# A change to a kernel

A Trainium2 kernel in raw Bass. Each change is traced through the code before it is run; then its result is given, and at the end why.

## The inputs

From the reference program:

~~~python
kernel_name = 'mk_flamingo_gated_d4_seqx_r8_8bc4fb'
~~~

The reference program's inputs, by name, type and shape:

~~~text
x: float32 [16, 128, 256]
ctx_2048: float32 [16, 128, 256]
g_xattn: float32 [4]
g_ffn: float32 [4]
L0_xattn_ssm_kernel: float32 [16, 256]
L0_xattn_D: float32 [16]
L0_ffn_router_w: float32 [64, 256]
L0_ffn_gate_up_proj: float32 [64, 128, 256]
L0_ffn_down_proj: float32 [64, 256, 64]
L0_ffn_shared_gate_w: float32 [64, 256]
L0_ffn_shared_up_w: float32 [64, 256]
L0_ffn_shared_down_w: float32 [256, 64]
L0_ffn_shared_expert_gate_w: float32 [1, 256]
L1_xattn_Wq: float32 [256, 256]
L1_xattn_Wk: float32 [256, 256]
L1_xattn_Wv: float32 [256, 256]
L1_ffn_router_w: float32 [256, 8]
L1_ffn_w1: float32 [8, 256, 1024]
L1_ffn_w2: float32 [8, 512, 256]
L1_ffn_w_gate: float32 [256, 1024]
L1_ffn_w_up: float32 [256, 1024]
L1_ffn_w_down: float32 [1024, 256]
L2_xattn_Wq: float32 [256, 256]
L2_xattn_bq: float32 [256]
L2_xattn_Wkv: float32 [256, 512]
L2_xattn_bkv: float32 [512]
L2_xattn_Wp: float32 [256, 256]
L2_xattn_bp: float32 [256]
L2_ffn_W1: float32 [1024, 256]
L2_ffn_b1: float32 [1024]
L2_ffn_W2: float32 [256, 1024]
L2_ffn_b2: float32 [256]
L2_ffn_s_act1: float32 [1]
L2_ffn_s_act2: float32 [1]
L3_ffn_w1: float32 [1024, 256]
L3_ffn_w2: float32 [256, 1024]
~~~

## The kernel

This version passes the check below. Parts that the changes do not touch are left out, as marked.

~~~python
from contextlib import ExitStack, contextmanager
import numpy as np
import concourse.bass as bass
from concourse import mybir
F32 = mybir.dt.float32
F16 = mybir.dt.float16
BF16 = mybir.dt.bfloat16
ALU = mybir.AluOpType
ACT = mybir.ActivationFunctionType
AXX = mybir.AxisListType.X
P = 128
NB = 16
D = 256
KT = D // P
T = NB * P
# ... lines 16 to 18 left out
def make_shared(nc, ctx, g_xattn, g_ffn):
    sh = Shared()
    def sb(n, shape, dt=F32):
        return ctx.enter_context(nc.sbuf_tensor(n, shape, dt))
    sh.X = sb("X", [P, NB, D])
    sh.H = sb("H", [P, NB, D])
    sh.gates = sb("gates", [P, 8])
    graw = sb("graw", [P, 8])
    sh.eps = sb("eps", [P, 1])
    sh.stats = sb("row_stats", [P, NB, 6])
    sh.mv = sb("row_mv", [P, NB, 2])
    sh.ident = sb("ident", [P, P])
    sh.ident16 = sb("ident16", [P, P], BF16)
    sh.identh = sb("identh", [P, P], F16)
    s_load = sh.s_load = nc.alloc_semaphore(name="setup_load")
    s_ident = nc.alloc_semaphore(name="setup_ident")
    s_set = sh.s_set = nc.alloc_semaphore(name="setup_set")
    with nc.Block() as block:
        @block.sync
        def _(sp):
            sp.dma_start(graw[:, 0:4], g_xattn.partition_broadcast(P)).then_inc(s_load, 16)
            sp.dma_start(graw[:, 4:8], g_ffn.partition_broadcast(P)).then_inc(s_load, 16)
        @block.gpsimd
        def _(pool):
            nc.gpsimd.memset(sh.eps[:, :], EPS).then_inc(s_set, 1)
            nc.gpsimd.memset(sh.ident[:, :], 0.0).then_inc(s_set, 1)
            pool.wait_ge(s_set, 2)
            nc.gpsimd.affine_select(out=sh.ident[:, :], in_=sh.ident[:, :], compare_op=ALU.not_equal, fill=1.0,
                                    base=0, pattern=[[-1, P]], channel_multiplier=1).then_inc(s_ident, 1)
        @block.vector
        def _(dve):
            dve.wait_ge(s_ident, 1)
            nc.vector.tensor_copy(sh.ident16[:, :], sh.ident[:, :])
            nc.vector.tensor_copy(sh.identh[:, :], sh.ident[:, :])
    sh.graw = graw
    return sh
def make_gates(nc, sh, act):
    act.wait_ge(sh.s_load, 32)
    for i in range(2):
        nc.scalar.activation(sh.gates[:, i::2], sh.graw[:, 4 * i:4 * i + 4], ACT.Tanh).then_inc(sh.s_set, 1)
class Layernorm:
    def __init__(self, nc, ctx, sh, name):
        self.nc, self.sh = nc, sh
        self.s_stats, self.s_mv, self.s_std, self.s_rstd, self.s_norm = (
            nc.alloc_semaphore(name=f"{name}_{x}") for x in ("stats", "mv", "std", "rstd", "norm"))
        self.stats = ctx.enter_context(nc.sbuf_tensor(name + "_stats", [P, NB, 6], F32))
        self.mv = ctx.enter_context(nc.sbuf_tensor(name + "_mv", [P, NB, 2], F32))
        self.std = ctx.enter_context(nc.sbuf_tensor(name + "_std", [P, NB], F32))
        self.rstd = ctx.enter_context(nc.sbuf_tensor(name + "_rstd", [P, NB], F32))
# ... lines 68 to 96 left out
def long_convolution(nc, sh, x, ctx_flip, ctxT_flip, ssm_pad, ssm_D):
# ... lines 98 to 110 left out
    with ExitStack() as ctx:
        def sb(n, shape, dt=F32):
            return ctx.enter_context(nc.sbuf_tensor("conv_" + n, shape, dt))
        def sem(n):
            return nc.alloc_semaphore(name="conv_" + n)
# ... lines 116 to 131 left out
        rows = nc.dram_tensor("conv_rows", [4, NB, P, D], F16, kind="Internal").ap()
        gate = sh.gates[:, 0:1]
# ... lines 134 to 147 left out
        with nc.Block() as block:
            @block.sync
            def _(sp):
# ... lines 151 to 171 left out
                sp.dma_start(dvals[:, :], ssm_D.partition_broadcast(P)).then_inc(s_dvals, 16)
# ... lines 173 to 184 left out
            def _(act):
# ... lines 186 to 208 left out
                def copy(k):
# ... lines 210 to 213 left out
                    nc.scalar.activation(Sc[:, (n - 1) % 2, :, :], S[:, k % NS, :, 0:W], ACT.Copy).then_inc(s_c, 1)
# ... lines 215 to 233 left out
            def _(pool):
# ... lines 235 to 245 left out
                for k in range(GROUPS):
                    if by_pool[k]:
                        n = counted(k)
                        pool.wait_ge(s_c, n)
# ... lines 250 to 256 left out
            def _(dve):
# ... lines 258 to 264 left out
                def scales(c):
                    dve.wait_ge(s_std, c + 1)
                    nc.vector.reciprocal(rstd[:, quarter(c)], std[:, quarter(c)]).then_inc(s_rstd, 1)
                    dve.wait_ge(s_rstd, c + 1)
                    nc.vector.scalar_tensor_tensor(out=shift[:, quarter(c)], in0=mv[:, quarter(c), 0], scalar=-1.0, in1=rstd[:, quarter(c)],
                                                   op0=ALU.mult, op1=ALU.mult).then_inc(s_shift, 1)
# ... lines 271 to 312 left out
            def _(pe):
                def scores(k):
# ... lines 315 to 317 left out
                    if k >= NS:
                        pe.wait_ge(s_c if by_pool[k - NS] else s_Ad, counted(k - NS))
# ... lines 320 to 351 left out
class Transposed:
    PAIRS = NB // 2
    def __init__(self, nc, ctx, sh, name, norm=None):
        self.nc, self.sh, self.norm = nc, sh, norm
        self.s_hi, self.s_lo, self.s_T, self.s_even, self.s_odd = (
            nc.alloc_semaphore(name=f"{name}_{n}") for n in ("hi", "lo", "T", "even", "odd"))
        self.parts = ctx.enter_context(nc.sbuf_tensor(name + "_parts", [P, 2, 2, 2, D], F16))
        self.TP = ctx.enter_context(nc.psum_tensor(name + "_TP", [P, 2, 2, 8 * P], F16))
# ... lines 360 to 373 left out
        nc, sh = self.nc, self.sh
# ... lines 375 to 390 left out
        nc, sh = self.nc, self.sh
# ... lines 392 to 425 left out
class NormTransposed:
# ... lines 427 to 430 left out
    def __init__(self, nc, ctx, sh, name):
        self.nc, self.sh = nc, sh
        self.s_stats, self.s_mv, self.s_std, self.s_rstd, self.s_shift, self.s_norm, self.s_T, self.s_hi, self.s_lo = (
            nc.alloc_semaphore(name=f"{name}_{x}") for x in ("stats", "mv", "std", "rstd", "shift", "norm", "T", "hi", "lo"))
        self.stats = ctx.enter_context(nc.sbuf_tensor(name + "_stats", [P, NB, 6], F32))
        self.mv = ctx.enter_context(nc.sbuf_tensor(name + "_mv", [P, NB, 2], F32))
        self.std, self.rstd, self.shift = (ctx.enter_context(nc.sbuf_tensor(f"{name}_{x}", [P, NB], F32)) for x in ("std", "rstd", "shift"))
# ... lines 438 to 444 left out
    def vector(self, dve):
        nc, sh = self.nc, self.sh
# ... lines 447 to 452 left out
        def scales(c):
            q = self.quarter(c)
            dve.wait_ge(self.s_std, c + 1)
            nc.vector.reciprocal(self.rstd[:, q], self.std[:, q]).then_inc(self.s_rstd, 1)
            dve.wait_ge(self.s_rstd, c + 1)
            nc.vector.scalar_tensor_tensor(out=self.shift[:, q], in0=self.mv[:, q, 0], scalar=-1.0, in1=self.rstd[:, q],
                                           op0=ALU.mult, op1=ALU.mult).then_inc(self.s_shift, 1)
# ... lines 460 to 473 left out
        nc, sh = self.nc, self.sh
# ... lines 475 to 517 left out
        def _(sp):
            for step in steps:
                step.sync(sp)
        @block.scalar
        def _(act):
            for step in steps:
                step.scalar(act)
        @block.vector
        def _(dve):
            for step in steps:
                step.vector(dve)
        @block.tensor
        def _(pe):
            for step in steps:
                step.tensor(pe)
PRODUCTS = ((0, 0), (0, 1), (1, 0))
class MoE:
    def __init__(self, experts, top, tiles, rows, chunk):
        self.experts, self.top, self.tiles, self.rows, self.chunk = experts, top, tiles, rows, chunk
# ... lines 537 to 539 left out
class ExpertWeights:
    FIRST = 3
    def __init__(self, nc, ctx, sh, m, w, name):
        self.nc, self.sh, self.m, self.w = nc, sh, m, w
        self.n = m.tiles // m.chunk
        self.s_load = [nc.alloc_semaphore(name=f"{name}_load{i}") for i in range(self.n)]
        self.s_hi, self.s_lo = (nc.alloc_semaphore(name=f"{name}_{x}") for x in ("hi", "lo"))
        sh.W = ctx.enter_context(nc.sbuf_tensor(name, [P, m.tiles + 2 * m.chunk, 2, TW], F16))
# ... lines 548 to 553 left out
    def sync(self, sp):
        C = self.m.chunk * TW
        for i in range(self.n):
            sp.dma_start(self.source(i), self.w[:, i * C:(i + 1) * C]).then_inc(self.s_load[i], 16)
    def landed(self, sp):
        for s_load in self.s_load:
            sp.wait_ge(s_load, 16)
    def scalar(self, act):
        for i in range(self.FIRST):
            act.wait_ge(self.s_load[i], 16)
# ... lines 564 to 575 left out
def route(nc, sh, m, hT, load, router, weights_T, name):
# ... lines 577 to 579 left out
    with ExitStack() as ctx:
        def sb(n, shape, dt=F32):
            return ctx.enter_context(nc.sbuf_tensor(f"{name}_{n}", shape, dt))
        def sem(n):
            return nc.alloc_semaphore(name=f"{name}_{n}")
# ... lines 585 to 601 left out
        s_load, s_hi, s_lo, s_L, s_d, s_e, s_comb, s_CT, s_ct, s_out, s_Lc = map(sem, (
            "load", "hi", "lo", "L", "chain", "exp", "comb", "CT", "ct", "out", "Lc"))
        with nc.Block() as block:
            @block.sync
            def _(sp):
                sp.dma_start(rw[:, :, :], router).then_inc(s_load, 16)
# ... lines 608 to 613 left out
            def _(act):
                hT.scalar(act)
                act.wait_ge(s_load, 16)
# ... lines 617 to 646 left out
                def chained(ins):
                    done[0] += 1
                    ins.then_inc(s_d, 1)
                    dve.wait_ge(s_d, done[0])
# ... lines 651 to 683 left out
def experts(nc, sh, m, load, weights_T, gate, name):
    CT = 512
    NC = T // CT
    NF = m.tiles
    uses = ((NF + 1) // 2, NF // 2)
    with ExitStack() as ctx:
        def sb(n, shape, dt=F32):
            return ctx.enter_context(nc.sbuf_tensor(f"{name}_{n}", shape, dt))
        def sems2(n):
            return [nc.alloc_semaphore(name=f"{name}_{n}{u}") for u in range(2)]
# ... lines 694 to 703 left out
        s_res = nc.alloc_semaphore(name=name + "_res")
        s_zero = nc.alloc_semaphore(name=name + "_zero")
        READY = load.FIRST * m.chunk
        s_whi, s_wlo = (nc.alloc_semaphore(name=f"{name}_{x}") for x in ("whi", "wlo"))
# ... lines 708 to 723 left out
        with nc.Block() as block:
# ... lines 725 to 734 left out
            def _(act):
# ... lines 736 to 745 left out
                def split(f):
                    act.wait_ge(s_wlo, f - 2 * m.chunk + 1)
                    nc.scalar.activation(sh.W[:, f, 0, :], load.tile(f), ACT.Copy).then_inc(s_whi, 1)
# ... lines 749 to 752 left out
            def _(dve):
# ... lines 754 to 770 left out
                def split(f):
                    dve.wait_ge(s_whi, f - READY + 1)
                    nc.vector.tensor_tensor(sh.W[:, f, 1, :], load.tile(f), sh.W[:, f, 0, :], ALU.subtract).then_inc(s_wlo, 1)
# ... lines 774 to 785 left out
            def _(pe):
# ... lines 787 to 807 left out
                def chunk(c, weights):
# ... lines 809 to 814 left out
                    with pe.Fori(0, NI) as i:
                        weights(i * 2 + 3)
# ... lines 817 to 820 left out
                    weights(NF)
# ... lines 822 to 830 left out
class LoadSplit:
    def __init__(self, nc, ctx, items, name):
        self.nc, self.items = nc, items
        self.s_load = [nc.alloc_semaphore(name=f"{name}_load{i}") for i in range(len(items))]
        self.s_hi = nc.alloc_semaphore(name=name + "_hi")
        self.stages = [ctx.enter_context(nc.sbuf_tensor(f"{name}_stage{i}", [P, src.shape[1]], F32)) for i, (_, src) in enumerate(items)]
    def sync(self, sp):
        for s_load, stage, (_, src) in zip(self.s_load, self.stages, self.items):
            sp.dma_start(stage[:, :], src).then_inc(s_load, 16)
    def scalar(self, act):
        for s_load, stage, (dst, _) in zip(self.s_load, self.stages, self.items):
            act.wait_ge(s_load, 16)
            self.nc.scalar.activation(dst[:, 0, :], stage[:, :], ACT.Copy).then_inc(self.s_hi, 1)
    def vector(self, dve):
        for i, (stage, (dst, _)) in enumerate(zip(self.stages, self.items)):
            dve.wait_ge(self.s_hi, i + 1)
# ... lines 847 to 853 stand in the diff
    NG = NH // GH
    HALF = NG // 2
    NR = 4
    QT = 4
# ... lines 858 to 860 left out
    with ExitStack() as ctx:
        def sb(n, shape, dt=F32, where=ctx):
            return where.enter_context(nc.sbuf_tensor("rms_" + n, shape, dt))
        def sem(n):
            return nc.alloc_semaphore(name="rms_" + n)
# ... lines 866 to 870 left out
        nothing = sb("nothing", [P, clear.shape[1]], F16)
# ... lines 872 to 886 left out
        with ExitStack() as inner:
# ... lines 888 to 898 left out
            with ExitStack() as head:
                turned = NormTransposed(nc, head, sh, "rms_hT")
                with nc.Block() as block:
                    @block.sync
                    def _(sp):
                        sp.dma_start(fq[:, :, :].rearrange("p k n -> p (k n)"), weights["q"]).then_inc(s_fq, 16)
                        sp.dma_start(fkv[:, :, :].rearrange("p k n -> p (k n)"), weights["kv"]).then_inc(s_fkv, 16)
                        src = ctxT.rearrange("p (k n) -> p k n", k=KT)
                        for c in range(QUARTERS):
                            sp.dma_start(fc[:, :, c * CQ:(c + 1) * CQ], src[:, :, c * CQ:(c + 1) * CQ]).then_inc(s_fc[c], 16)
# ... lines 909 to 918 left out
                    def _(act):
                        turned.scalar(act)
                    @block.vector
                    def _(dve):
                        turned.vector(dve)
                    @block.tensor
                    def _(pe):
                        turned.tensor(pe)
# ... lines 927 to 930 left out
            with nc.Block() as block:
                @block.sync
                def _(sp):
                    n = clear.shape[0] // P
                    sp.wait_ge(s_zero, 1)
                    for i in range(n):
                        sp.dma_start(clear[i * P:(i + 1) * P, :], nothing[:, :]).then_inc(s_clear, 16)
                    sp.wait_ge(s_clear, 16 * n)
# ... lines 939 to 1023 left out
        S = ctx.enter_context(nc.psum_tensor("rms_S", [P, 2, 2, HALF, P], F32))
        O = ctx.enter_context(nc.psum_tensor("rms_O", [P, 2, HALF, P], F32))
        B = ctx.enter_context(nc.psum_tensor("rms_B", [P, HALF, GH, SLOT], F32))
        s_TQ, s_TK, s_qT, s_kT, s_S, s_E, s_O, s_oT, s_B, s_inv, s_on, s_res = map(sem, (
# ... lines 1028 to 1037 stand in the diff
                    values_staged(t)
            @block.tensor
            def _(pe):
                def turn(t, st, done):
# ... lines 1042 to 1129 left out
            def _(dve):
# ... lines 1131 to 1141 left out
                def output(t, half):
# ... lines 1143 to 1151 left out
                    nc.vector.scalar_tensor_tensor(out=xs, in0=on[:, half, :, :].rearrange("p h d -> p (h d)"), scalar=gate, in1=xs,
                                                   op0=ALU.mult, op1=ALU.add).then_inc(s_res, 1)
                def next_statistics(t):
                    dve.wait_ge(s_res, 2 * t + 2)
                    nc.vector.bn_stats(sh.stats[:, t, :], sh.X[:, t, :]).then_inc(s_stats, 1)
# ... lines 1157 to 1162 stand in the diff
                        output(t - 1, 1)
                    evacuate(t, 0)
                    if t + 1 < NB:
                        keys(t + 1)
                    output(t, 0)
                    evacuate(t, 1)
                    if t >= 2:
# ... lines 1170 to 1175 stand in the diff
                next_moments(NB - 1)
MAGIC = 1.5 * 2.0 ** 23
SLOT_TILE = 256
SLOT_TILES = 2 * T // SLOT_TILE + 7
def sparse_mixture(nc, sh, w, router, xs_rows, ys_rows, gate, name):
# ... lines 1181 to 1186 left out
    with ExitStack() as ctx:
        def sb(n, shape, dt=F32):
            return ctx.enter_context(nc.sbuf_tensor(f"{name}_{n}", shape, dt))
        def sem(n):
            return nc.alloc_semaphore(name=f"{name}_{n}")
# ... lines 1192 to 1212 left out
        before = sb("before", [P, NE, NE])
# ... lines 1214 to 1254 left out
        with nc.Block() as block:
            @block.sync
            def _(sp):
# ... lines 1258 to 1260 left out
                def load(s):
                    if s >= 3:
                        sp.wait_ge(s_U, FIRST + (s - 3) * 2 + 2)
                    sp.dma_start_transpose(xs[:, s % 3, :, :], xs_rows[s * SLOT_TILE:(s + 1) * SLOT_TILE, :]).then_inc(s_xs[s % 3], 16)
# ... lines 1265 to 1344 left out
            def _(dve):
# ... lines 1346 to 1407 left out
                def weights():
# ... lines 1409 to 1419 left out
                def output(c):
                    x = sh.X[:, 4 * c:4 * c + 4, :]
                    nc.vector.scalar_tensor_tensor(out=x, in0=O[:, :, :], scalar=gate, in1=x, op0=ALU.mult, op1=ALU.add).then_inc(s_res, 1)
# ... lines 1423 to 1593 left out
class TokensTransposed:
    def __init__(self, nc, ctx, sh, name, ints, ready):
        self.nc, self.sh, self.ints, self.ready = nc, sh, ints, ready
        self.s_T, self.s_read = (nc.alloc_semaphore(name=f"{name}_{n}") for n in ("T", "read"))
        self.TP = ctx.enter_context(nc.psum_tensor(name + "_TP", [P, 2, 4, P], F32))
# ... lines 1599 to 1605 left out
    def tensor(self, pe):
        pe.wait_ge(self.ready, 1)
        with pe.Fori(0, NB // 4) as four:
            for i in range(4):
                t = four * 4 + i
                pe.wait_ge(self.s_read, t + 1)
                for k in range(KT):
# ... lines 1613 to 1648 stand in the diff
    def start(self, dve):
        self.chained = chain_on(dve, self.s_c)
    def magnitudes(self, dve, i):
        if i == 0:
            dve.wait_ge(self.s_load, 96)
        self.nc.vector.tensor_reduce(out=self.am[:, i:i + 1], in_=(self.f1, self.f2)[i][:, :], axis=AXX, op=ALU.max,
                                     apply_absolute_value=True).then_inc(self.s_am, 1)
    def scales(self, dve, gate):
        nc, chained, c, sa, rsa, sw = self.nc, self.chained, self.c, self.sa, self.rsa, self.sw
        chained(nc.vector.reciprocal(rsa[:, :], sa[:, :]))
        dve.wait_ge(self.s_amx, 1)
        chained(nc.vector.tensor_scalar(sw[:, :], self.amx[:, :], 1.0 / 7.0, None, ALU.mult))
        chained(nc.vector.reciprocal(self.rsw[:, :], sw[:, :]))
        chained(nc.vector.tensor_tensor(c[:, 0:2], sa[:, :], sw[:, :], ALU.mult))
        chained(nc.vector.reciprocal(c[:, 2:4], c[:, 0:2]))
        chained(nc.vector.tensor_tensor(c[:, 4:5], c[:, 0:1], rsa[:, 1:2], ALU.mult))
        chained(nc.vector.tensor_tensor(c[:, 5:6], c[:, 1:2], gate, ALU.mult))
    def hidden_bias(self, dve):
        nc, chained, c, b = self.nc, self.chained, self.c, self.b1
        chained(nc.vector.tensor_scalar(b[:, :], b[:, :], c[:, 2:3], MAGIC, ALU.mult, ALU.add))
        chained(nc.vector.tensor_scalar(b[:, :], b[:, :], MAGIC, 2.0 ** 31 - 1, ALU.subtract, ALU.min))
        chained(nc.vector.tensor_scalar(b[:, :], b[:, :], -2.0 ** 31, c[:, 0:1], ALU.max, ALU.mult))
        chained(nc.vector.tensor_scalar(b[:, :], b[:, :], self.rsa[:, 1:2], None, ALU.mult))
    def output_bias(self, dve):
# ... lines 1673 to 1686 stand in the diff
    NG = NH // GH
    LN255 = float(np.log(255.0))
    with ExitStack() as ctx:
        def sb(n, shape, dt=F32, where=ctx):
            return where.enter_context(nc.sbuf_tensor("qa_" + n, shape, dt))
        def sem(n):
            return nc.alloc_semaphore(name="qa_" + n)
# ... lines 1694 to 1699 left out
        with ExitStack() as inner:
            cf = sb("cf", [P, KT, T], F32, inner)
            cT = sb("cT", [P, 2, KT, T], F16, inner)
            wqf, wkf, wvf, wpf = (sb(x, [P, KT * D], F32, inner) for x in ("wqf", "wkf", "wvf", "wpf"))
            wq, wk, wv = (sb(x, [P, 2, KT * D], F16, inner) for x in ("wq", "wk", "wv"))
            rows = sb("rows", [1, 2, D], F32, inner)
            rows16 = sb("rows16", [1, 2, 2, D], F16, inner)
            ones = sb("ones", [1, P], F16, inner)
            bp = sb("bp", [P, D], F32, inner)
            bv = sb("bv", [P, KT], F32, inner)
            std, rstd, shift = (sb(x, [P, NB], F32, inner) for x in ("std", "rstd", "shift"))
            sk, rk, rq = (sb(x, [P, NB, NH], F32, inner) for x in ("sk", "rk", "rq"))
            Z = sb("Z", [P, 3, 2 * D], F32, inner)
            stack = sb("stack", [P, NB, NH, SLOT], F16, inner)
# ... lines 1714 to 1720 stand in the diff
            VP = inner.enter_context(nc.psum_tensor("qa_VP", [P, 2, 512], F32))
            TR = inner.enter_context(nc.psum_tensor("qa_TR", [P, 2, 8, P], F16))
            s_c = [sem(f"c{c}") for c in range(Q)]
            (s_wk, s_wv, s_wq, s_wp, s_b, s_chi, s_clo, s_wkhi, s_wvhi, s_wqhi, s_wklo, s_wvlo, s_wqlo, s_ones, s_rhi, s_rlo, s_bp,
# ... lines 1725 to 1743 left out
            def of_pair(scales, p):
                return scales[:, 2 * p:2 * p + 2, :].rearrange("p t h -> p (t h)")
            wide = [P, 2 * NH, HD]
            with nc.Block() as block:
                @block.sync
                def _(sp):
                    cols = a["ctxT"].rearrange("p (k n) -> p k n", k=KT)
                    sp.dma_start(wkf[:, :], a["qa_wk"]).then_inc(s_wk, 16)
                    sp.dma_start(cf[:, :, columns(0)], cols[:, :, columns(0)]).then_inc(s_c[0], 16)
                    sp.dma_start(rows[:, 0, :], a["qa_bq"].partition_broadcast(1)).then_inc(s_b, 16)
                    sp.dma_start(rows[:, 1, :], a["qa_bk"].partition_broadcast(1)).then_inc(s_b, 16)
                    for c in range(1, Q):
                        sp.dma_start(cf[:, :, columns(c)], cols[:, :, columns(c)]).then_inc(s_c[c], 16)
# ... lines 1757 to 1759 left out
                    sp.dma_start(bp[:, :], a["qa_bp"].partition_broadcast(P)).then_inc(s_wp, 16)
                    sp.dma_start(wpf[:, :], a["qa_wp"]).then_inc(s_wp, 16)
                    next_weights.load(sp)
                @block.gpsimd
                def _(pool):
# ... lines 1765 to 1778 left out
                    pool.wait_ge(s_b, 32)
                    nc.gpsimd.tensor_copy(rows16[:, 0, :, :], rows[:, :, :]).then_inc(s_rhi, 1)
                    pool.wait_ge(s_rhi, 1)
                    nc.gpsimd.tensor_tensor(rows16[:, 1, :, :], rows[:, :, :], rows16[:, 0, :, :], ALU.subtract).then_inc(s_rlo, 1)
                    for c in range(Q):
                        context_low(c)
                    weights_low(wv, wvf, s_wvhi, s_wvlo)
# ... lines 1786 to 1792 stand in the diff
                        nc.gpsimd.tensor_tensor(sh.X[:, t, :], sh.X[:, t, :], bp[:, :], ALU.add).then_inc(s_x, 1)
                    for p in range(PAIRS):
                        pool.wait_ge(s_qi, p + 1)
                        nc.gpsimd.tensor_copy(slots(p, 1), slots(p, 0)).then_inc(s_qdup, 1)
# ... lines 1797 to 1887 left out
                def _(act):
# ... lines 1889 to 1891 left out
                    def context_high(c):
                        act.wait_ge(s_c[c], 16)
# ... lines 1894 to 1944 left out
                def _(dve):
                    chained = chain_on(dve, s_chain)
                    def scales(c):
                        dve.wait_ge(s_std, c + 1)
                        nc.vector.reciprocal(rstd[:, quarter(c)], std[:, quarter(c)]).then_inc(s_rstd, 1)
                        dve.wait_ge(s_rstd, c + 1)
                        nc.vector.scalar_tensor_tensor(out=shift[:, quarter(c)], in0=sh.mv[:, quarter(c), 0], scalar=-1.0, in1=rstd[:, quarter(c)],
                                                       op0=ALU.mult, op1=ALU.mult).then_inc(s_shift, 1)
# ... lines 1953 to 1955 left out
                    def divided(p, scales_, inverse, floor, freed):
# ... lines 1957 to 1963 left out
                    def keys(p):
# ... lines 1965 to 1967 left out
                        divided(p, sk, rk, 1e-8, s_evk)
# ... lines 1969 to 1971 left out
                    def queries(p):
# ... lines 1973 to 1975 left out
                        divided(p, sq, rq, 4e-8, s_evq)
# ... lines 1977 to 1987 left out
                        chained(last)
                        nc.vector.tensor_scalar(ints[:, :, :], vT[:, :, :], MAGIC, None, ALU.subtract).then_inc(s_vi, 1)
                    for c in range(Q):
# ... lines 1991 to 2023 stand in the diff
                    nc.vector.tensor_scalar(scales_, scales_, float(HD) ** -0.5, None, ALU.mult)
        units = NB * NH
        pairs_of_units = units // 2
# ... lines 2027 to 2051 left out
        with ExitStack() as pctx:
# ... lines 2053 to 2060 left out
            with nc.Block() as block:
                @block.sync
                def _(sp):
                    for u in range(units):
                        sp.wait_ge(s_E, u + 1)
                        if u >= RING:
                            sp.wait_ge(s_cast, u - RING + 1)
                        sp.dma_start_transpose(eT[:, u % RING, :, :], e8[:, u % RING, :].bitcast(U16)).then_inc(s_X[u % RING], 16)
# ... lines 2069 to 2163 left out
                def _(act):
# ... lines 2165 to 2172 left out
                    def gated(t):
# ... lines 2174 to 2176 left out
                        nc.scalar.activation(y[:, :], Y, ACT.Copy, scale=gate).then_inc(s_y, 1)
# ... lines 2178 to 2193 left out
                def _(dve):
                    def maximum(a_pass, n, so_far, greatest):
# ... lines 2196 to 2199 left out
                        nc.vector.tensor_scalar(target, S[:, banks[0]:banks[-1] + 1, :], sq[:, t, h:h + 1], so_far,
                                                ALU.mult, ALU.max, accum_out=greatest).then_inc(s_mx, 1)
# ... lines 2202 to 2219 left out
    def chained(ins):
        done[0] += 1
        ins.then_inc(s, 1)
        eng.wait_ge(s, done[0])
    return chained
def quantised_ffn(nc, sh, weights, next_buffers):
    NF = weights.NF
# ... lines 2227 to 2230 left out
    w1, w2, b1, b2, c = weights.w1, weights.w2, weights.b1, weights.b2, weights.c
    with ExitStack() as ctx:
        def sb(n, shape, dt=F32):
            return ctx.enter_context(nc.sbuf_tensor("qf_" + n, shape, dt))
        def sem(n):
            return nc.alloc_semaphore(name="qf_" + n)
# ... lines 2237 to 2252 left out
        with nc.Block() as block:
            @block.gpsimd
            def _(pool):
                nc.gpsimd.memset(ones[:, :], 1.0).then_inc(s_ones, 1)
                next_buffers.fill(pool)
            @block.tensor
            def _(pe):
# ... lines 2260 to 2276 left out
                def biases(q):
# ... lines 2278 to 2306 left out
            def _(act):
# ... lines 2308 to 2317 left out
                def relu(n):
# ... lines 2319 to 2322 left out
                    nc.scalar.activation(r[:, n % RING, :], Hp[:, n % RING, :], ACT.Relu, bias=b1[:, f:f + 1], scale=c[:, 4:5]).then_inc(s_r, 1)
# ... lines 2324 to 2337 left out
            def _(dve):
# ... lines 2339 to 2344 left out
                def scales(q):
# ... lines 2346 to 2348 left out
                    nc.vector.tensor_scalar(scale[:, quarter(q)], rstd[:, quarter(q)], weights.rsa[:, 0:1], None, ALU.mult).then_inc(s_scale, 1)
# ... lines 2350 to 2352 left out
                def integers(q):
                    dve.wait_ge(s_norm, (q + 1) * Q)
                    nc.vector.tensor_scalar(Z[:, q % 2, :, :], sh.H[:, quarter(q), :], MAGIC, MAGIC, ALU.add, ALU.subtract).then_inc(s_Z, 1)
                    dve.wait_ge(s_Z, q + 1)
                    nc.vector.tensor_scalar(ints[:, quarter(q), :], Z[:, q % 2, :, :], 7.0, -8.0, ALU.min, ALU.max).then_inc(s_ints, 1)
# ... lines 2358 to 2387 left out
class TernaryWeights:
    F, NF = 1024, 8
    def __init__(self, nc, ctx, a):
        self.nc, self.a = nc, a
        self.w1 = ctx.enter_context(nc.sbuf_tensor("tf_w1", [P, 2, KT, self.F], F16))
        self.w2 = ctx.enter_context(nc.sbuf_tensor("tf_w2", [P, self.NF, D], F16))
        self.s2b = ctx.enter_context(nc.sbuf_tensor("tf_s2b", [P, D], F32))
    def prepare(self, ctx):
        nc, F, NF = self.nc, self.F, self.NF
        def sb(n, shape, dt=F32):
            return ctx.enter_context(nc.sbuf_tensor("tf_" + n, shape, dt))
        def sem(n):
            return nc.alloc_semaphore(name="tf_" + n)
        self.f1 = sb("f1", [P, NF, D])
        self.f2 = sb("f2", [P, KT, F])
# ... lines 2403 to 2407 left out
        self.dram = nc.dram_tensor("tf_scales", [P, KT], F32, kind="Internal").ap()
        self.s_f1, self.s_f2, self.s_c, self.s_n1, self.s_s2, self.s_n2, self.s_w, self.s_out, self.s_in = map(sem, (
            "f1", "f2", "wchain", "n1", "s2", "n2", "turned", "scales_out", "scales_in"))
    def load(self, sp):
        sp.dma_start(self.f1[:, :, :], self.a["tf_w1"]).then_inc(self.s_f1, 16)
        sp.dma_start(self.f2[:, :, :], self.a["tf_w2"]).then_inc(self.s_f2, 16)
    def turn(self, sp):
        sp.wait_ge(self.s_s2, 1)
        sp.dma_start(self.dram, self.s2[:, :]).then_inc(self.s_out, 16)
        sp.wait_ge(self.s_out, 16)
        sp.dma_start(self.s2b[:, :], self.dram.rearrange("p m -> (p m)").partition_broadcast(P)).then_inc(self.s_in, 16)
        sp.wait_ge(self.s_n1, 2 * self.NF)
        for f in range(self.NF):
            for part in range(2):
                sp.dma_start_transpose(self.w1[:, part, :, f * P:(f + 1) * P], self.n1[:, part, f, :]).then_inc(self.s_w, 16)
        sp.wait_ge(self.s_n2, 1)
        for m in range(KT):
            sp.dma_start_transpose(self.w2[:, :, m * P:(m + 1) * P], self.n2[:, m, :]).then_inc(self.s_w, 16)
        sp.wait_ge(self.s_w, 16 * (2 * self.NF + KT))
        sp.wait_ge(self.s_in, 16)
    def start(self, dve):
        self.chained = chain_on(dve, self.s_c)
    def first_scales(self, dve):
        nc, chained = self.nc, self.chained
        dve.wait_ge(self.s_f1, 16)
        chained(nc.vector.tensor_reduce(out=self.s1[:, :], in_=self.f1[:, :, :], axis=AXX, op=ALU.add, apply_absolute_value=True))
# ... lines 2434 to 2436 left out
        nc, chained = self.nc, self.chained
# ... lines 2438 to 2451 left out
    def second_scales(self, dve):
        nc, chained = self.nc, self.chained
        dve.wait_ge(self.s_f2, 16)
        chained(nc.vector.tensor_reduce(out=self.s2[:, :], in_=self.f2[:, :, :], axis=AXX, op=ALU.add, apply_absolute_value=True))
        nc.vector.tensor_scalar(self.s2[:, :], self.s2[:, :], 1.0 / self.F, 1e-5, ALU.mult, ALU.max).then_inc(self.s_s2, 1)
# ... lines 2457 to 2459 left out
        nc, chained = self.nc, self.chained
# ... lines 2461 to 2465 left out
    def second_integers(self, dve):
        self.nc.vector.tensor_scalar(self.n2[:, :, :], self.f2[:, :, :], -1.0, None, ALU.max).then_inc(self.s_n2, 1)
class CausalBuffers:
    SLOT, CW, NH, HD = 64, 32, 16, 16
    PARTS = 3 * HD
    def __init__(self, nc, ctx):
        self.nc = nc
        def sb(n, shape, dt=F32):
            return ctx.enter_context(nc.sbuf_tensor("ca_" + n, shape, dt))
# ... lines 2475 to 2479 left out
        self.s_set, self.s_mask = (nc.alloc_semaphore(name="ca_" + n) for n in ("set", "mask"))
# ... lines 2481 to 2493 left out
def causal_attention(nc, sh, a, gate, next_weights, buffers):
# ... lines 2495 to 2504 left out
    with ExitStack() as ctx:
        def sb(n, shape, dt=F32):
            return ctx.enter_context(nc.sbuf_tensor("ca_" + n, shape, dt))
        def sem(n):
            return nc.alloc_semaphore(name="ca_" + n)
# ... lines 2510 to 2538 left out
        with nc.Block() as block:
            @block.sync
            def _(sp):
                for c in range(NB // Q):
                    sp.dma_start(cx[:, quarter(c), :], a["ctx"][quarter(c)].rearrange("b p d -> p b d")).then_inc(s_cx[c], 16)
                next_weights.load(sp)
                next_weights.turn(sp)
# ... lines 2546 to 2612 left out
            def _(dve):
# ... lines 2614 to 2619 left out
                def scales(c):
                    dve.wait_ge(s_std, c + 1)
                    nc.vector.reciprocal(rstd[:, quarter(c)], std[:, quarter(c)]).then_inc(s_rstd, 1)
                    dve.wait_ge(s_rstd, c + 1)
                    nc.vector.scalar_tensor_tensor(out=shift[:, quarter(c)], in0=mv[:, quarter(c), 0], scalar=-1.0, in1=rstd[:, quarter(c)],
                                                   op0=ALU.mult, op1=ALU.mult).then_inc(s_shift, 1)
# ... lines 2626 to 2781 left out
def ternary_ffn(nc, sh, weights, gate, out):
    F, NF = weights.F, weights.NF
    Q = 4
    NQ = NB // Q
    w1, w2 = weights.w1, weights.w2
    with ExitStack() as ctx:
        def sb(n, shape, dt=F32):
            return ctx.enter_context(nc.sbuf_tensor("tf_" + n, shape, dt))
        def sem(n):
            return nc.alloc_semaphore(name="tf_" + n)
        stats = sb("stats", [P, NB, 6])
        mv = sb("mv", [P, NB, 2])
        std, rstd, shift, am, inv1, ra = (sb(x, [P, NB]) for x in ("std", "rstd", "shift", "am", "inv1", "ra"))
# ... lines 2795 to 2813 left out
        with nc.Block() as block:
            @block.sync
            def _(sp):
                for c in range(NQ):
                    sp.wait_ge(s_res, (c + 1) * Q)
                    sp.dma_start(out[quarter(c)].rearrange("b p d -> p b d"), sh.X[:, quarter(c), :]).then_inc(s_out, 16)
                sp.wait_ge(s_out, 16 * NQ)
            @block.gpsimd
            def _(pool):
                nc.gpsimd.memset(magic[:, :], -MAGIC).then_inc(s_magic, 1)
                for t in range(NB):
                    pool.wait_ge(s_tmp, t + 1)
                    nc.gpsimd.tensor_tensor(sh.X[:, t, :], sh.X[:, t, :], tmp[:, t % 2, :], ALU.add).then_inc(s_res, 1)
# ... lines 2827 to 2874 left out
            def _(act):
# ... lines 2876 to 2890 left out
                def integers(t):
                    act.wait_ge(s_z, t + 1)
                    if t >= 2:
                        act.wait_ge(s_T, t - 1)
                    nc.scalar.activation(gi[:, t % 2, :], z[:, t % 2, :], ACT.Identity, bias=magic[:, 0:1]).then_inc(s_gi, 1)
# ... lines 2896 to 2920 left out
            def _(dve):
# ... lines 2922 to 2927 left out
                def scales(c):
                    dve.wait_ge(s_std, c + 1)
                    nc.vector.reciprocal(rstd[:, quarter(c)], std[:, quarter(c)]).then_inc(s_rstd, 1)
                    dve.wait_ge(s_rstd, c + 1)
                    nc.vector.scalar_tensor_tensor(out=shift[:, quarter(c)], in0=mv[:, quarter(c), 0], scalar=-1.0, in1=rstd[:, quarter(c)],
                                                   op0=ALU.mult, op1=ALU.mult).then_inc(s_shift, 1)
                def steps(c):
                    dve.wait_ge(s_norm, (c + 1) * Q)
                    nc.vector.tensor_reduce(out=am[:, quarter(c)], in_=sh.H[:, quarter(c), :], axis=AXX, op=ALU.max,
                                            apply_absolute_value=True).then_inc(s_am, 1)
                    dve.wait_ge(s_am, c + 1)
                    nc.vector.tensor_scalar(inv1[:, quarter(c)], am[:, quarter(c)], 1e-5, 1.0 / 127.0, ALU.max, ALU.mult).then_inc(s_inv, 1)
# ... lines 2940 to 2942 left out
                def integers(t):
                    nc.vector.tensor_scalar(Z[:, t, :], sh.H[:, t, :], ra[:, t:t + 1], MAGIC, ALU.mult, ALU.add).then_inc(s_Z, 1)
                    dve.wait_ge(s_Z, t + 1)
                    nc.vector.tensor_scalar(ints[:, t, :], Z[:, t, :], MAGIC, 127.0, ALU.subtract, ALU.min).then_inc(s_ints, 1)
                def rounded(t):
# ... lines 2948 to 2957 left out
                    nc.vector.tensor_tensor(ga2[:, t:t + 1], inv2[:, t:t + 1], gate, ALU.mult).then_inc(s_ga, 1)
# ... lines 2959 to 2979 left out
                for t in range(NB):
# ... lines 2981 to 2983 left out
                    if t >= 2 and t + 6 < NB:
                        if t % Q == 2:
                            steps((t + 6) // Q)
                        integers(t + 6)
# ... lines 2988 to 2990 left out
    before = nc.snapshot_sems()
# ... lines 2992 to 2994 left out
def program(nc, a, out):
    with ExitStack() as ctx:
        sh = make_shared(nc, ctx, a["g_xattn"], a["g_ffn"])
        with own_semaphores(nc):
            long_convolution(nc, sh, a["x"], a["ctx_flip"], a["ctxT_flip"], a["ssm_pad"], a["ssm_D"])
        sh.hT = ctx.enter_context(nc.sbuf_tensor("hT", [P, 2, KT, T], F16))
        weights_T = nc.dram_tensor("weights_T", [MOE0.rows, T], F32, kind="Internal").ap()
        xs_rows = nc.dram_tensor("moe1_xs_rows", [SLOT_TILES * SLOT_TILE, 2 * D], F16, kind="Internal").ap()
        ys_rows = nc.dram_tensor("moe1_ys_rows", [SLOT_TILES * SLOT_TILE, D], F32, kind="Internal").ap()
        def mixture(m, layer):
            with ExitStack() as wide:
                load = ExpertWeights(nc, wide, sh, m, a[f"moe{layer}_w"], f"moe{layer}_W")
                with ExitStack() as head:
                    hT = NormTransposed(nc, head, sh, f"moe{layer}_hT")
                    route(nc, sh, m, hT, load, a[f"moe{layer}_router"], weights_T[0:m.rows, :], f"moe{layer}_route")
# ... lines 3010 to 3022 stand in the diff
        with own_semaphores(nc):
            ternary = TernaryWeights(nc, ctx, a)
            causal_attention(nc, sh, a, sh.gates[:, 6:7], ternary, buffers)
        with own_semaphores(nc):
            ternary_ffn(nc, sh, ternary, sh.gates[:, 7:8], out)
def stationary(w):
    return w.T.reshape(-1, P, w.shape[0]).transpose(1, 0, 2).reshape(P, -1)
def by_tile(gate, up, down):
    F = down.shape[0] // P
    cols = [w.reshape(KT, P, F, P).transpose(1, 2, 0, 3).reshape(P, F, KT * P) for w in (gate, up)]
    cols.append(down.reshape(F, P, D).transpose(1, 0, 2))
    return np.concatenate(cols, axis=2).reshape(P, F * TW)
def expert_layouts(n):
    gu = n["L0_ffn_gate_up_proj"]
    I = gu.shape[1] // 2
# ... lines 3038 to 3042 left out
    w1 = n["L1_ffn_w1"]
    F = w1.shape[2] // 2
    gate1 = np.concatenate([n["L1_ffn_w_gate"], w1[:, :, :F].transpose(1, 0, 2).reshape(D, -1)], axis=1)
    up1 = np.concatenate([n["L1_ffn_w_up"], w1[:, :, F:].transpose(1, 0, 2).reshape(D, -1)], axis=1)
# ... lines 3047 to 3051 left out
def kernel(**inputs):
# ... lines 3053 to 3065 left out
    kv = np.concatenate([n["L1_xattn_Wk"], n["L1_xattn_Wv"]])
# ... lines 3067 to 3088 left out
~~~

## The check

Each version is built for the chip and then run in the instruction-level simulator with its race detector on. The run must end, and the outputs must be finite and agree with the reference within bounds. A version can fail by a data race, a semaphore race, a deadlock, NaN or inf, wrong values, a read of memory that it has not written, or a refusal by the build. The simulator fills memory that was never written with NaN and refuses most reads of bytes that still belong to an earlier tile.

## Change 1, to the kernel above

~~~diff
--- before.py
+++ after.py
@@ -847,7 +847,7 @@
             self.nc.vector.tensor_tensor(dst[:, 1, :], stage[:, :], dst[:, 0, :], ALU.subtract)
     def tensor(self, pe):
         pass
-def rms_attention(nc, sh, ctxT, weights, gate, clear):
+def rms_attention(nc, sh, ctxT, weights, gate, clear, staged, staged_gate):
     NH, HD = 32, 8
     SLOT = 32
     GH = P // SLOT
@@ -1028,10 +1028,17 @@
             "TQ", "TK", "qT", "kT", "S", "E", "O", "oT", "B", "inv", "on", "res"))
         s_stats = sem("next_stats")
         ROUNDS = NB * NR
+        staged.prepare(ctx)
         with nc.Block() as block:
+            @block.sync
+            def _(sp):
+                staged.load(sp)
+                staged.store(sp)
             @block.gpsimd
             def _(pool):
                 for t in range(2, NB):
+                    if t == 7:
+                        staged.greatest(pool)
                     pool.wait_ge(s_TK, t - 1)
                     stacks(pool, t)
                     pool.wait_ge(s_O, 2 * (t - 1))
@@ -1157,6 +1164,7 @@
                 def next_moments(t):
                     dve.wait_ge(s_stats, t + 1)
                     nc.vector.bn_aggr(sh.mv[:, t, :], sh.stats[:, t, :])
+                staged.start(dve)
                 keys(0)
                 for t in range(NB):
                     if t:
@@ -1170,6 +1178,18 @@
                         next_moments(t - 2)
                     if t:
                         next_statistics(t - 1)
+                    if t in (2, 3):
+                        staged.magnitudes(dve, t - 2)
+                    if t == 7:
+                        staged.scales(dve, staged_gate)
+                    if t in (8, 10):
+                        staged.divided(dve, (t - 8) // 2)
+                    if t in (9, 11):
+                        staged.integers(dve, (t - 9) // 2)
+                    if t == 12:
+                        staged.hidden_bias(dve)
+                    if t == 13:
+                        staged.output_bias(dve)
                 output(NB - 1, 1)
                 next_moments(NB - 2)
                 next_statistics(NB - 1)
@@ -1613,36 +1633,46 @@
                     last = self.nc.tensor.matmul(self.TP[:, i % 2, k, :], self.ints[:, t, k * P:(k + 1) * P], self.sh.identh[:, :],
                                                  start=True, stop=True)
                 last.then_inc(self.s_T, 1)
-class QuantisedWeights:
+class StagedWeights:
     F, NF = 1024, 8
-    def __init__(self, nc, ctx, a):
+    CONSTANTS = 8 + D + 8 + 2
+    def __init__(self, nc, a):
         self.nc, self.a = nc, a
-        def sb(n, shape, dt=F32):
-            return ctx.enter_context(nc.sbuf_tensor("qf_" + n, shape, dt))
-        self.w1 = sb("w1", [P, KT * self.F], F16)
-        self.w2 = sb("w2", [P, self.NF * D], F16)
-        self.b1 = sb("b1", [P, self.NF])
-        self.b2 = sb("b2", [P, D])
-        self.sa = sb("sa", [P, 2])
-        self.rsa = sb("rsa", [P, 2])
-        self.c = sb("c", [P, 8])
+        def dram(n, width, dt):
+            return nc.dram_tensor("qf_home_" + n, [P, width], dt, kind="Internal").ap()
+        self.home1, self.home2 = dram("w1", KT * self.F, F16), dram("w2", self.NF * D, F16)
+        self.home_constants = dram("constants", self.CONSTANTS, F32)
     def prepare(self, ctx):
         nc = self.nc
         def sb(n, shape, dt=F32):
-            return ctx.enter_context(nc.sbuf_tensor("qf_" + n, shape, dt))
+            return ctx.enter_context(nc.sbuf_tensor("staged_" + n, shape, dt))
         self.f1 = sb("f1", [P, KT * self.F])
         self.f2 = sb("f2", [P, self.NF * D])
+        self.q1 = sb("q1", [P, KT * self.F], F16)
+        self.q2 = sb("q2", [P, self.NF * D], F16)
+        self.constants = sb("constants", [P, self.CONSTANTS])
+        self.b1, self.b2 = self.constants[:, 0:8], self.constants[:, 8:8 + D]
+        self.c, self.rsa = self.constants[:, 8 + D:16 + D], self.constants[:, 16 + D:18 + D]
+        self.sa = sb("sa", [P, 2])
         self.am, self.amx, self.sw, self.rsw = (sb(x, [P, 2]) for x in ("am", "amx", "sw", "rsw"))
-        self.s_load, self.s_am, self.s_amx, self.s_c, self.s_w = (
-            nc.alloc_semaphore(name="qf_" + n) for n in ("load", "am", "amx", "wchain", "weights"))
+        self.s_load, self.s_am, self.s_amx, self.s_c, self.s_w, self.s_b, self.s_home = (
+            nc.alloc_semaphore(name="staged_" + n) for n in ("load", "am", "amx", "wchain", "weights", "biases", "home"))
     def load(self, sp):
         a = self.a
         sp.dma_start(self.f1[:, :], a["qf_w1"]).then_inc(self.s_load, 16)
         sp.dma_start(self.f2[:, :], a["qf_w2"]).then_inc(self.s_load, 16)
-        sp.dma_start(self.b1[:, :], a["qf_b1"]).then_inc(self.s_load, 16)
-        sp.dma_start(self.b2[:, :], a["qf_b2"].partition_broadcast(P)).then_inc(self.s_load, 16)
+        sp.dma_start(self.b1, a["qf_b1"]).then_inc(self.s_load, 16)
+        sp.dma_start(self.b2, a["qf_b2"].partition_broadcast(P)).then_inc(self.s_load, 16)
         sp.dma_start(self.sa[:, 0:1], a["qf_s1"].partition_broadcast(P)).then_inc(self.s_load, 16)
         sp.dma_start(self.sa[:, 1:2], a["qf_s2"].partition_broadcast(P)).then_inc(self.s_load, 16)
+    def store(self, sp):
+        sp.wait_ge(self.s_w, 1)
+        sp.dma_start(self.home1, self.q1[:, :]).then_inc(self.s_home, 16)
+        sp.wait_ge(self.s_w, 2)
+        sp.dma_start(self.home2, self.q2[:, :]).then_inc(self.s_home, 16)
+        sp.wait_ge(self.s_b, 1)
+        sp.dma_start(self.home_constants, self.constants[:, :]).then_inc(self.s_home, 16)
+        sp.wait_ge(self.s_home, 48)
     def greatest(self, pool):
         pool.wait_ge(self.s_am, 2)
         self.nc.gpsimd.partition_all_reduce(self.amx[:, :], self.am[:, :], P, bass.bass_isa.ReduceOp.max).then_inc(self.s_amx, 1)
@@ -1673,14 +1703,31 @@
         nc, chained, c, b = self.nc, self.chained, self.c, self.b2
         chained(nc.vector.tensor_scalar(b[:, :], b[:, :], c[:, 3:4], MAGIC, ALU.mult, ALU.add))
         chained(nc.vector.tensor_scalar(b[:, :], b[:, :], MAGIC, 2.0 ** 31 - 1, ALU.subtract, ALU.min))
-        chained(nc.vector.tensor_scalar(b[:, :], b[:, :], -2.0 ** 31, None, ALU.max))
+        nc.vector.tensor_scalar(b[:, :], b[:, :], -2.0 ** 31, None, ALU.max).then_inc(self.s_b, 1)
     def divided(self, dve, i):
         f = (self.f1, self.f2)[i]
         self.chained(self.nc.vector.tensor_scalar(f[:, :], f[:, :], self.rsw[:, i:i + 1], MAGIC, ALU.mult, ALU.add))
     def integers(self, dve, i):
-        f, w = (self.f1, self.f2)[i], (self.w1, self.w2)[i]
+        f, w = (self.f1, self.f2)[i], (self.q1, self.q2)[i]
         self.nc.vector.tensor_scalar(w[:, :], f[:, :], MAGIC, None, ALU.subtract).then_inc(self.s_w, 1)
-def quantised_attention(nc, sh, a, gate, next_weights, next_gate):
+class QuantisedWeights:
+    F, NF = StagedWeights.F, StagedWeights.NF
+    def __init__(self, nc, ctx, staged):
+        self.nc, self.staged = nc, staged
+        def sb(n, shape, dt=F32):
+            return ctx.enter_context(nc.sbuf_tensor("qf_" + n, shape, dt))
+        self.w1 = sb("w1", [P, KT * self.F], F16)
+        self.w2 = sb("w2", [P, self.NF * D], F16)
+        self.constants = sb("constants", [P, staged.CONSTANTS])
+        self.b1, self.b2 = self.constants[:, 0:8], self.constants[:, 8:8 + D]
+        self.c, self.rsa = self.constants[:, 8 + D:16 + D], self.constants[:, 16 + D:18 + D]
+        self.s_load = nc.alloc_semaphore(name="qf_load")
+    def load(self, sp):
+        sp.dma_start(self.w1[:, :], self.staged.home1).then_inc(self.s_load, 16)
+        sp.dma_start(self.w2[:, :], self.staged.home2).then_inc(self.s_load, 16)
+        sp.dma_start(self.constants[:, :], self.staged.home_constants).then_inc(self.s_load, 16)
+        sp.wait_ge(self.s_load, 48)
+def quantised_attention(nc, sh, a, gate, next_weights):
     NH, HD = 16, 16
     SLOT = 2 * HD
     GH = P // SLOT
@@ -1714,7 +1761,6 @@
             ints = sb("ints", [P, KT, T], F16, inner)
             sv = sb("sv", [P, KT], F32, inner)
             rsv = sb("rsv", [P, KT], F32, inner)
-            next_weights.prepare(inner)
             vT = cf
             HT = inner.enter_context(nc.psum_tensor("qa_hT_TP", [P, 2, KT, 2, P], F32))
             QP = inner.enter_context(nc.psum_tensor("qa_QP", [P, 2, 2, D], F32))
@@ -1786,7 +1832,6 @@
                     weights_low(wq, wqf, s_wqhi, s_wqlo)
                     for p in range(PAIRS):
                         key_halves(p)
-                    next_weights.greatest(pool)
                     pool.wait_ge(s_norm, NB)
                     pool.wait_ge(s_bp, 1)
                     for t in range(NB):
@@ -1991,33 +2036,21 @@
                         scales(c)
                     for p in range(PAIRS):
                         keys(p)
-                    next_weights.start(dve)
                     low(0)
-                    next_weights.magnitudes(dve, 0)
                     low(1)
-                    next_weights.magnitudes(dve, 1)
                     low(2)
                     dve.wait_ge(s_wp, 32)
                     nc.vector.tensor_scalar(bp[:, :], bp[:, :], gate, None, ALU.mult).then_inc(s_bp, 1)
                     low(3)
-                    next_weights.scales(dve, next_gate)
                     low(4)
-                    next_weights.divided(dve, 0)
                     low(5)
-                    next_weights.integers(dve, 0)
-                    next_weights.hidden_bias(dve)
                     low(6)
-                    next_weights.output_bias(dve)
                     low(7)
                     value_integers()
                     for m in range(KT):
                         nc.vector.tensor_scalar(wpf[:, m * D:(m + 1) * D], wpf[:, m * D:(m + 1) * D], sv[:, m:m + 1], None, ALU.mult).then_inc(s_wps, 1)
                     for p in range(PAIRS):
                         queries(p)
-                        if p == 3:
-                            next_weights.divided(dve, 1)
-                        if p == 5:
-                            next_weights.integers(dve, 1)
                     dve.wait_ge(s_wphi, 1)
                     nc.vector.tensor_tensor(wp[:, 1, :], wpf[:, :], wp[:, 0, :], ALU.subtract)
                     scales_ = sq[:, :, :].rearrange("p t h -> p (t h)")
@@ -3010,13 +3043,14 @@
                 experts(nc, sh, m, load, weights_T, sh.gates[:, 2 * layer + 1:2 * layer + 2], f"moe{layer}")
         with own_semaphores(nc):
             mixture(MOE0, 0)
+        staged = StagedWeights(nc, a)
         with own_semaphores(nc):
-            rms_attention(nc, sh, a["ctxT"], {"q": a["rms_wq"], "kv": a["rms_wkv"]}, sh.gates[:, 2:3], xs_rows)
+            rms_attention(nc, sh, a["ctxT"], {"q": a["rms_wq"], "kv": a["rms_wkv"]}, sh.gates[:, 2:3], xs_rows, staged, sh.gates[:, 5:6])
         with own_semaphores(nc):
             sparse_mixture(nc, sh, a["moe1_w"], a["moe1_router"], xs_rows, ys_rows, sh.gates[:, 3:4], "moe1")
         with own_semaphores(nc):
-            quantised = QuantisedWeights(nc, ctx, a)
-            quantised_attention(nc, sh, a, sh.gates[:, 4:5], quantised, sh.gates[:, 5:6])
+            quantised = QuantisedWeights(nc, ctx, staged)
+            quantised_attention(nc, sh, a, sh.gates[:, 4:5], quantised)
         with own_semaphores(nc):
             buffers = CausalBuffers(nc, ctx)
             quantised_ffn(nc, sh, quantised, buffers)
~~~

### Trace

1. The diff, hunk by hunk.
 - `rms_attention` takes `staged, staged_gate`.
 - `staged.prepare(ctx)` allocates SBUF f1, f2, q1, q2, constants, sa, am, amx, sw, rsw and seven semaphores. A sync body runs `load` and `store`. Pool gets `greatest` at t = 7.
 - DVE gets `start`, then `magnitudes` at t = 2, 3, `scales` at 7, `divided` at 8, 10, `integers` at 9, 11, `hidden_bias` at 12 and `output_bias` at 13.
 - `StagedWeights` puts b1, b2, c and rsa inside one `constants` tensor of `8 + D + 8 + 2` columns, with three DRAM homes.
 - `output_bias` now ends on `s_b`; `integers` writes q1 and q2.
 - The new `QuantisedWeights` reloads w1, w2 and constants from DRAM.
 - `quantised_attention` loses prepare, greatest and the weight calls on DVE.
 - `program` builds `staged` before the attention and passes it on.

2. Shapes and dtypes. f1 is [128, 2048] F32 (8 KiB per partition), f2 the same, q1 and q2 4 KiB each, and constants has 8 + 256 + 8 + 2 = 274 columns, 1,096 bytes. That is about 25 KiB. The other allocations in `rms_attention` are left out, so no total can be formed. Homes are [128, 2048] F16 and [128, 274] F32, equal in shape and dtype to source and destination, so no DMA casts. The Trainium skill's DMA page ties a cast to GpSimd; none is needed on SP.

3. Can DVE and Pool wait on each other for ever? DVE at t = 2 runs `dve.wait_ge(self.s_load, 96)`: six DMAs of 16 each give 96, and SP issues them with no wait in front. `magnitudes` at t = 2 and 3 raise `s_am` to 2. Pool at t = 7, before `pool.wait_ge(s_TK, 6)`, waits for `s_am` 2 and raises `s_amx` to 1. DVE's t = 7 `scales` waits for that 1. Pool's preceding trip t = 6 needs `s_TK` 5 and `s_O` 10, that is, tiles up to 4, which DVE has passed by its t = 7. The printed waits form no cycle; the unprinted parts of `stacks` cannot be checked.

4. Is the chain on DVE sound? `start` binds `chained` to `s_c` in the DVE body before use. In `scales` there are seven chained instructions, so the waits are 1 to 7; `divided` at t = 8 makes 8 and at t = 10 makes 9. Each is followed by a DVE wait, so `integers` at t = 9 reads a finished f1. `hidden_bias` adds four (13), and `output_bias` two chained (15) plus the last with `s_b`. `sa` and b1 were covered by the 96. Every increment of `s_c` comes from DVE and is waited on before the next, so no wait can be met by the wrong one.

5. Does SP read finished data? `sp.wait_ge(self.s_w, 1)` is met by the t = 9 `integers`, whose output is q1; `s_w` 2 is q2. `s_b` 1 comes with the last write of b2; c, rsa and b1 were completed before it by chained waits on the same engine. `sp.wait_ge(self.s_home, 48)` counts all three stores fully. The skill's DMA page says only the full count shows that the data landed, and 48 is the full total of three.

6. Which bytes does `sp.dma_start(self.home_constants, self.constants[:, :])` read, and who wrote each? Columns by column:
 - 0 to 7: b1, by DMA, then `hidden_bias`.
 - 8 to 263: b2, by the broadcast DMA, then `output_bias`.
 - 264 to 271: `self.c`.
 - 272 and 273: rsa, by `nc.vector.reciprocal(rsa[:, :], sa[:, :])`.
 
 For `self.c`, `scales` writes `c[:, 0:2]`, `c[:, 2:4]`, `c[:, 4:5]` and `c[:, 5:6]`: columns 264 to 269. The bodies of `scales` and `hidden_bias` are printed in full, and the latter only reads c. `output_bias` only reads `c[:, 3:4]`.

7. Are c columns 6 and 7 (270 and 271) written anywhere else? `prepare` has no memset, and `load` writes only `self.f1`, `self.f2`, `self.b1`, `self.b2` and the separate `sa`. `divided` and `integers` touch f and q. No printed line writes those 8 bytes per partition. Before the change c was a tensor `[P, 8]` whose uses were single columns such as `c[:, 4:5]`, so the two spare columns were never read. The store now takes the whole row of 274, spare columns included. The read covers 128 partitions of 8 bytes that hold either the fill NaN or what an earlier tensor left there.

8. Does the value matter downstream? `QuantisedWeights.load` copies all 274 columns back, and the printed consumers use `c[:, 4:5]` and `rsa[:, 0:1]`; the spare columns feed no printed arithmetic. So wrong output values are not expected from it; the fault is the read itself, at the third store.

9. The reload. `sp.dma_start(self.w1[:, :], self.staged.home1)` runs two kernels' blocks later, after SP's wait for 48 in an earlier Block. `s_load` is waited to 48 inside `load`. DRAM homes are built outside `own_semaphores`, and staged semaphores are not used after their scope. These close, as printed.

10. Removed code in `quantised_attention`. The waits that go are on `s_am`, `s_amx`, `s_load` and `s_c` of the weights only; `low`, `queries` and `value_integers` use `s_chain` and others. `quantised_ffn` unpacks w1, w2, b1, b2, c, all of which the new class has. The signature and call of `quantised_attention` agree at five arguments.

11. Weighing. The order of the new work holds on every printed wait. What remains is certain on any schedule: the constants store reads two columns that nothing wrote. The likely report is a read of unwritten memory; the same bytes could instead be reported as NaN on the way, and a pass would require stale finite bytes there and no check of them. The forecast is a failure at the store of `constants`.

Verdict before the run: it reads memory that it has not written, or goes out of bounds (chance of passing: 14 in 100).

### Result

The version read memory that it had not written, or went out of bounds.

~~~text
RuntimeError: Attempt to read data for sbuf tensor staged_constants (id: 91) accessed memory that's potentially conflicting with
  - rms_root (line 863, 
~~~

## Trying a fix

Steps 6 and 7 found the fault: the `home_constants` store reads columns 270 and 271 of `staged_constants`, which nothing writes. The message, cut after line 863 (the `sb` helper's allocation), shows bytes still held by `rms_root`. A repair can write them before `s_b`; a memset keeps the layout.

~~~diff
--- before.py
+++ after.py
@@ -1694,4 +1694,5 @@
         chained(nc.vector.tensor_tensor(c[:, 4:5], c[:, 0:1], rsa[:, 1:2], ALU.mult))
         chained(nc.vector.tensor_tensor(c[:, 5:6], c[:, 1:2], gate, ALU.mult))
+        chained(nc.vector.memset(c[:, 6:8], 0.0))
     def hidden_bias(self, dve):
         nc, chained, c, b = self.nc, self.chained, self.c, self.b1
~~~

With the memset all 274 columns are written before `output_bias` raises `s_b`, so the third store reads only defined bytes. The chain grows by one to 16 increments, which `done` counts itself, and no SBUF is added. The reload and the later blocks have not yet been reached by a run, so a second hidden fault there, perhaps in space or in left-out lines, is the remaining risk. Passing is likely. Chance of passing: 85 in 100.

The patched version passed the check.

The run confirms that the unwritten columns were the whole obstacle: with `c[:, 6:8]` set, the store, the reload and the later blocks pass in the simulator; the patched version was not run on a chip. The patch cures the read at its source and keeps the change whole. It adds one more chained DVE instruction at t = 7. Narrowing `CONSTANTS` to leave out the two columns is another place to mend, not run.

## Why change 1 failed

The rule comes from the stated check: a version can fail by a read of memory that it has not written, and most reads of bytes that still belong to an earlier tile are refused, whether or not the value is used later. Before the change `c` was a separate `[P, 8]` tensor that no printed line read whole.

On a chip the store would carry two stale columns to DRAM and back. No printed consumer uses them, and the old `c` left them unwritten and passed, so only the checker objects (not run).

The trace in hindsight. Step 7 decided it, with step 6's column list. Step 7 has a false phrase: "whose uses were single columns such as `c[:, 4:5]`"; `c[:, 0:2]` and `c[:, 2:4]` are two columns wide, though none reaches columns 6 and 7. Step 4's 15 chained instructions before `s_b` become 16 in the patched version. Step 7 left open fill NaN or an earlier tensor's bytes; the message settles it as an earlier tensor's. Step 3 could not check the left-out `stacks`, and step 2 formed no space total; the patched version built and passed with both as they were.

To carry over. When separate small tensors are packed into one and moved by a single whole-tensor DMA, list the columns each instruction writes; spare columns that no slice touched before are now read.
